# Moving the first chunk's LayerNorm statistics ahead into the preceding window's transposes on VectorE

A Trainium2 kernel in raw Bass, reviewed for correctness before it was run.

## The reference

~~~python
import numpy as np
import jax
import jax.numpy as jnp
def _softmax(x, axis=-1):
    return jax.nn.softmax(x, axis=axis)
def _gelu(x):
    return jax.nn.gelu(x, approximate=True)
def _silu(x):
    return jax.nn.silu(x)
def _sigmoid(x):
    return jax.nn.sigmoid(x)
def _layernorm(x, axis=-1, eps=1e-05):
    m = jnp.mean(x, axis=axis, keepdims=True)
    v = jnp.var(x, axis=axis, keepdims=True)
    return (x - m) / jnp.sqrt(v + eps)
def _scatter_add(tgt, idx, src, axis=0):
    return tgt.at[idx].add(src)
def _segment_sum(src, seg, n):
    return jax.ops.segment_sum(src, seg, n)
kernel_name = 'mk_adj_preln_d1_adj_r2_455312'
def setup_inputs(seed: int=0):
    np.random.seed(seed)
    _w = jnp.asarray
    def _rec_inputs():
        import jax
        import jax.numpy as jnp
        _gk = jax.random.key(seed)
        x = -0.0005207 + 1.001 * jax.random.normal(jax.random.fold_in(_gk, 1), (8192, 128), jnp.float32)
        _a = jax.random.bernoulli(jax.random.fold_in(_gk, 2), 0.000976562, (8192, 8192))
        _a = jnp.logical_or(_a, jnp.eye(8192, dtype=bool))
        _af = _a.astype(jnp.float32)
        _af = _af * jax.random.uniform(jax.random.fold_in(_gk, 3), (8192, 8192), jnp.float32, 0.05, 1)
        adj = _af
        return (x, adj)
    x, adj = _rec_inputs()
    def _L0_gnn_setup():
        import jax, jax.numpy as jnp
        import numpy as np
        ALPHA = 0.1
        N, F = (8192, 128)
        key = jax.random.key(seed)
        k1, k2, k3 = jax.random.split(key, 3)
        x = jax.random.normal(k1, (N, F), dtype=jnp.float32)
        adj = jax.random.uniform(k2, (N, N), dtype=jnp.float32)
        h = jax.random.normal(k3, (N, F), dtype=jnp.float32)
        return {'x': x, 'adj': adj, 'h': h}
    _L0_gnn_all = _L0_gnn_setup()
    _L0_gnn_in = {k: v for k, v in _L0_gnn_all.items() if k in ('h',)}
    del _L0_gnn_all
    return {'x': x, 'adj': adj, 'L0_gnn_h': _L0_gnn_in['h']}
def reference(x, adj, L0_gnn_h):
    import jax
    import jax.numpy as jnp
    def _L0_gnn_ref(x, adj, h):
        import jax, jax.numpy as jnp
        import numpy as np
        ALPHA = 0.1
        N, F = (8192, 128)
        return (1.0 - ALPHA) * (adj @ x) + ALPHA * h
    h = jnp.maximum(_layernorm(x, axis=-1), 0.0)
    x = x + _L0_gnn_ref(h, adj, L0_gnn_h)
    return x
_drawn_inputs = setup_inputs
def setup_inputs(seed=0):
    import zlib
    import numpy as np
    out = dict(_drawn_inputs(seed))
    spreads = {}
    factors = {}
    for name, (base, spread) in spreads.items():
        noise = np.random.default_rng([zlib.crc32(name.encode()), seed]).standard_normal(out[name].shape)
        drawn = base * np.exp(spread * noise) if base else spread * noise
        out[name] = jnp.asarray(drawn.astype(out[name].dtype))
    for name, factor in factors.items():
        out[name] = (out[name] * factor).astype(out[name].dtype)
    return out
~~~

## The kernel before

This version passed the check below.

~~~python
import concourse.bass as bass
from concourse import mybir
from contextlib import ExitStack
def gnn_layer_kernel(nc: bass.Bass, x: bass.AP, adj: bass.AP, L0_gnn_h: bass.AP, out: bass.AP):
    fp32 = mybir.dt.float32
    fp32r = mybir.dt.float32r
    ALU = mybir.AluOpType
    ACT = mybir.ActivationFunctionType
    ALPHA, EPS = 0.1, 1e-5
    P, QUAD = 128, 32
    N, F = x.shape
    NQ = P // QUAD
    KQ = N // NQ
    CHUNK = 512
    CHUNKS = N // CHUNK
    BLOCKS = CHUNK // QUAD
    W = 256
    WINDOWS = KQ // W
    TILES = W // QUAD
    PAIRS = TILES // 2
    CPAIRS = WINDOWS * PAIRS
    ADJ_RING = 4
    AHEAD = ADJ_RING - 1
    X_RING = 4
    RING = 4
    PIECES = 2
    PW = W // PIECES
    S = CHUNK // P
    LOADED = 16 * NQ
    COPY_AT = 2
    WRITE_AT = 5
    STORE_AT = 6
    SPLIT = [(w, g) for w in range(WINDOWS) for g in range(PAIRS) if g % 2 == 0 or (w % 2 == 0 and g == 1)]
    PLAIN = [(w, g) for w in range(WINDOWS) for g in range(PAIRS) if (w, g) not in SPLIT]
    assert len(SPLIT) % RING == 0 and len(PLAIN) % RING == 0
    ON_VECTOR = [(w, g) for w, g in SPLIT if g == 1 and w < 4]
    ON_GPSIMD = [(w, g) for w, g in SPLIT if (w, g) not in ON_VECTOR]
    def pair(u, w, g):
        return u * CPAIRS + w * PAIRS + g
    def slot(kind, w, g):
        return kind.index((w, g)) % RING
    def held_slot_before(kind, u, w, g):
        i = kind.index((w, g)) - RING
        return pair(u, *kind[i]) if i >= 0 else pair(u - 1, *kind[i])
    adj_v = adj.rearrange("(u j r) (q w c) -> u q w r j c", j=BLOCKS, r=QUAD, q=NQ, w=WINDOWS)
    x_k = x.rearrange("(q w t c) f -> q w c t f", q=NQ, w=WINDOWS, c=QUAD)
    x_m = x.rearrange("(u p s) f -> u p s f", p=P, s=S)
    h_m = L0_gnn_h.rearrange("(u p s) f -> u p s f", p=P, s=S)
    out_m = out.rearrange("(u p s) f -> u p s f", p=P, s=S)
    ctx = ExitStack()
    with ctx:
        def sb(name, shape, dt=fp32):
            return ctx.enter_context(nc.sbuf_tensor(name, shape, dt))
        def sem(name):
            return ctx.enter_context(nc.semaphore(name))
        adj_sb = sb("adj_sb", [P, ADJ_RING, BLOCKS, W])
        plain_t = sb("plain_t", [P, RING, 2, CHUNK])
        raw_t = sb("raw_t", [P, RING, 2, CHUNK])
        a_hi = sb("a_hi", [P, RING, 2, CHUNK], fp32r)
        a_lo = sb("a_lo", [P, RING, 2, CHUNK], fp32r)
        x_sb = sb("x_sb", [P, X_RING, TILES, F])
        h_plain = sb("h_plain", [P, len(PLAIN), 2, F])
        h_hi = sb("h_hi", [P, len(SPLIT), 2, F], fp32r)
        h_lo = sb("h_lo", [P, len(SPLIT), 2, F], fp32r)
        acc_sb = sb("acc_sb", [P, CHUNK])
        x_res = sb("x_res", [P, S, F])
        h_res = sb("h_res", [P, S, F])
        out_sb = sb("out_sb", [P, S, F])
        ident = sb("ident", [P, P])
        stats = sb("stats", [P, TILES, 6])
        moments = sb("moments", [P, WINDOWS, TILES, 2])
        var_eps = sb("var_eps", [P, TILES])
        root = sb("root", [P, WINDOWS, TILES])
        recip = sb("recip", [P, TILES])
        newton = sb("newton", [P, TILES])
        rstd = sb("rstd", [P, WINDOWS, TILES])
        shift = sb("shift", [P, WINDOWS, TILES])
        acc = ctx.enter_context(nc.psum_tensor("acc", [P, 2, CHUNK], fp32))
        back = ctx.enter_context(nc.psum_tensor("back", [P, S, F], fp32))
        first_piece_loaded = [sem(f"first_piece_loaded{b}") for b in range(PIECES)]
        last_piece_loaded = [sem(f"last_piece_loaded{b}") for b in range(PIECES)]
        window_loaded = [sem(f"window_loaded{w}") for w in range(ADJ_RING)]
        x_loaded = [sem(f"x_loaded{w}") for w in range(WINDOWS)]
        ident_zeroed = sem("ident_zeroed")
        ident_ready = sem("ident_ready")
        stat_step = sem("stat_step")
        var_ready = sem("var_ready")
        root_ready = sem("root_ready")
        scales_ready = sem("scales_ready")
        h_ready = sem("h_ready")
        h_hi_ready = sem("h_hi_ready")
        h_lo_ready = sem("h_lo_ready")
        pair_transposed = sem("pair_transposed")
        a_hi_ready = sem("a_hi_ready")
        a_lo_gpsimd = sem("a_lo_gpsimd")
        a_lo_vector = sem("a_lo_vector")
        pair_used = sem("pair_used")
        acc_copied = sem("acc_copied")
        turned_back = sem("turned_back")
        res_loaded = sem("res_loaded")
        res_summed = sem("res_summed")
        out_ready = sem("out_ready")
        out_stored = sem("out_stored")
        block = ctx.enter_context(nc.Block())
        def load_window(eng, quadrants, u, w):
            for q in quadrants:
                eng.dma_start(adj_sb[q * QUAD:(q + 1) * QUAD, w % ADJ_RING, :, :],
                              adj_v[u, q, w]).then_inc(window_loaded[w % ADJ_RING], 16)
        def load_in_pieces(eng, quadrants, u, w, loaded):
            for b in range(PIECES):
                for q in quadrants:
                    eng.dma_start(adj_sb[q * QUAD:(q + 1) * QUAD, w % ADJ_RING, :, b * PW:(b + 1) * PW],
                                  adj_v[u, q, w, :, :, b * PW:(b + 1) * PW]).then_inc(loaded[b], 16)
        def wait_for_low_part(eng, u, w, g):
            if (w, g) in ON_VECTOR:
                eng.wait_ge(a_lo_vector, u * len(ON_VECTOR) + ON_VECTOR.index((w, g)) + 1)
            else:
                eng.wait_ge(a_lo_gpsimd, u * len(ON_GPSIMD) + ON_GPSIMD.index((w, g)) + 1)
        @block.gpsimd
        def _(pool):
            nc.gpsimd.memset(ident[:, :], 0.0).then_inc(ident_zeroed, 1)
            pool.wait_ge(ident_zeroed, 1)
            nc.gpsimd.affine_select(out=ident[:, :], in_=ident[:, :], compare_op=ALU.not_equal, fill=1.0,
                                    base=0, pattern=[[-1, P]], channel_multiplier=1).then_inc(ident_ready, 1)
            def low_part(u, w, g):
                i = SPLIT.index((w, g))
                pool.wait_ge(a_hi_ready, u * len(SPLIT) + i + 1)
                nc.gpsimd.tensor_tensor(a_lo[:, i % RING, :, :], raw_t[:, i % RING, :, :],
                                        a_hi[:, i % RING, :, :].bitcast(fp32), ALU.subtract).then_inc(a_lo_gpsimd, 1)
            for i, (w, g) in enumerate(SPLIT):
                pool.wait_ge(h_hi_ready, i + 1)
                nc.gpsimd.tensor_tensor(h_lo[:, i, :, :], x_sb[:, w % X_RING, 2 * g:2 * g + 2, :],
                                        h_hi[:, i, :, :].bitcast(fp32), ALU.subtract).then_inc(h_lo_ready, 1)
                if (w, g) in ON_GPSIMD:
                    low_part(0, w, g)
            with pool.Fori(1, CHUNKS) as u:
                for w, g in ON_GPSIMD:
                    low_part(u, w, g)
        @block.sync
        def _(sp):
            def load_x_window(w):
                for q in (0, 2, 1, 3):
                    sp.dma_start(x_sb[q * QUAD:(q + 1) * QUAD, w % X_RING, :, :], x_k[q, w]).then_inc(x_loaded[w], 16)
            load_x_window(0)
            load_in_pieces(sp, (0, 1), 0, 0, first_piece_loaded)
            for w in range(1, ADJ_RING):
                load_x_window(w)
                load_window(sp, (0, 1), 0, w)
            for w in range(ADJ_RING, WINDOWS):
                sp.wait_ge(h_ready, (w - X_RING + 1) * TILES)
                sp.wait_ge(h_lo_ready, sum(v <= w - X_RING for v, _ in SPLIT))
                load_x_window(w)
                sp.wait_ge(pair_transposed, pair(0, w - ADJ_RING + 1, 0))
                load_window(sp, (0, 1), 0, w)
            with sp.Fori(1, CHUNKS - 1) as u:
                for w in range(WINDOWS):
                    sp.wait_ge(pair_transposed, pair(u, w - ADJ_RING + 1, 0))
                    load_window(sp, (0, 1), u, w)
            for w in range(WINDOWS):
                sp.wait_ge(pair_transposed, pair(CHUNKS - 1, w - ADJ_RING + 1, 0))
                if w < WINDOWS - 1:
                    load_window(sp, (0, 1), CHUNKS - 1, w)
                else:
                    load_in_pieces(sp, (0, 1), CHUNKS - 1, w, last_piece_loaded)
        @block.scalar
        def _(act):
            load_in_pieces(act, (2, 3), 0, 0, first_piece_loaded)
            load_window(act, (2, 3), 0, 1)
            def load_ahead(u, w, first, last):
                if first and w == 0:
                    for v in range(2, AHEAD + 1):
                        load_window(act, (2, 3), 0, v)
                elif w + AHEAD < WINDOWS:
                    act.wait_ge(pair_transposed, pair(u, w, 0))
                    if last and w + AHEAD == WINDOWS - 1:
                        load_in_pieces(act, (2, 3), u, w + AHEAD, last_piece_loaded)
                    else:
                        load_window(act, (2, 3), u, w + AHEAD)
                elif not last:
                    act.wait_ge(pair_transposed, pair(u, w, 0))
                    load_window(act, (2, 3), u + 1, w + AHEAD - WINDOWS)
            def layernorm_window(w):
                act.wait_ge(var_ready, w + 1)
                nc.scalar.activation(root[:, w, :], var_eps[:, :], ACT.Sqrt).then_inc(root_ready, 1)
                act.wait_ge(scales_ready, w + 1)
                for t in range(TILES):
                    x_tile = x_sb[:, w % X_RING, t, :]
                    plain = (w, t // 2) in PLAIN
                    to = h_plain[:, PLAIN.index((w, t // 2)), t % 2, :] if plain else x_tile
                    nc.scalar.activation(to, x_tile, ACT.Relu, bias=shift[:, w, t:t + 1],
                                         scale=rstd[:, w, t:t + 1]).then_inc(h_ready, 1)
                for g in range(PAIRS):
                    if (w, g) in SPLIT:
                        act.wait_ge(h_ready, w * TILES + 2 * g + 2)
                        nc.scalar.copy(h_hi[:, SPLIT.index((w, g)), :, :],
                                       x_sb[:, w % X_RING, 2 * g:2 * g + 2, :]).then_inc(h_hi_ready, 1)
            def high_part(u, w, g, first):
                i = SPLIT.index((w, g))
                act.wait_ge(pair_transposed, pair(u, w, g) + 1)
                if not first or i >= RING:
                    act.wait_ge(pair_used, held_slot_before(SPLIT, u, w, g) + 1)
                nc.scalar.copy(a_hi[:, i % RING, :, :], raw_t[:, i % RING, :, :]).then_inc(a_hi_ready, 1)
            def load_residual(u, very_first):
                if not very_first:
                    act.wait_ge(out_ready, u)
                    act.wait_ge(out_stored, 16 * u)
                act.dma_start(x_res[:, :, :], x_m[u]).then_inc(res_loaded, 16)
                act.dma_start(h_res[:, :, :], h_m[u]).then_inc(res_loaded, 16)
            def copy_acc(u, parity, very_first):
                act.wait_ge(pair_used, pair(u + 1, 0, 0))
                if not very_first:
                    act.wait_ge(turned_back, u)
                nc.scalar.copy(acc_sb[:, :], acc[:, parity, :]).then_inc(acc_copied, 1)
            def store(u):
                act.wait_ge(out_ready, u + 1)
                act.dma_start(out_m[u], out_sb[:, :, :]).then_inc(out_stored, 16)
            def chunk(u, parity, first=False, second=False, last=False):
                for w in range(WINDOWS):
                    load_ahead(u, w, first, last)
                    if first:
                        layernorm_window(w)
                    elif w == 0:
                        load_residual(u - 1, second)
                    for g in range(PAIRS):
                        if (w, g) in SPLIT:
                            high_part(u, w, g, first)
                    if w == COPY_AT and not first:
                        copy_acc(u - 1, 1 - parity, second)
                    if w == STORE_AT and not first:
                        store(u - 1)
                        if last:
                            load_residual(u, False)
            chunk(0, 0, first=True)
            chunk(1, 1, second=True)
            with act.Fori(1, CHUNKS // 2 - 1) as two:
                chunk(2 * two, 0)
                chunk(2 * two + 1, 1)
            chunk(CHUNKS - 2, 0)
            chunk(CHUNKS - 1, 1, last=True)
            copy_acc(CHUNKS - 1, 1, False)
            store(CHUNKS - 1)
            act.wait_ge(out_stored, 16 * CHUNKS)
        @block.vector
        def _(dve):
            steps = [0]
            def step(ins):
                steps[0] += 1
                ins.then_inc(stat_step, 1)
                dve.wait_ge(stat_step, steps[0])
            def layernorm_scales(w):
                dve.wait_ge(x_loaded[w], LOADED)
                for t in range(TILES):
                    last = nc.vector.bn_stats(stats[:, t, :], x_sb[:, w % X_RING, t, :])
                step(last)
                for t in range(TILES):
                    last = nc.vector.bn_aggr(moments[:, w, t, :], stats[:, t, :])
                step(last)
                if w > 0:
                    dve.wait_ge(root_ready, w)
                nc.vector.tensor_scalar(var_eps[:, :], moments[:, w, :, 1], EPS, None,
                                        ALU.add).then_inc(var_ready, 1)
                dve.wait_ge(root_ready, w + 1)
                step(nc.vector.reciprocal(recip[:, :], root[:, w, :]))
                step(nc.vector.tensor_tensor(newton[:, :], var_eps[:, :], recip[:, :], ALU.mult))
                step(nc.vector.tensor_tensor(newton[:, :], newton[:, :], root[:, w, :], ALU.add))
                step(nc.vector.tensor_scalar(newton[:, :], newton[:, :], 0.5, None, ALU.mult))
                step(nc.vector.reciprocal(rstd[:, w, :], newton[:, :]))
                nc.vector.scalar_tensor_tensor(out=shift[:, w, :], in0=moments[:, w, :, 0], scalar=-1.0,
                                               in1=rstd[:, w, :], op0=ALU.mult,
                                               op1=ALU.mult).then_inc(scales_ready, 1)
            def transpose_pair(u, w, g, first):
                if (w, g) in SPLIT:
                    i = SPLIT.index((w, g))
                    to = raw_t[:, i % RING, :, :]
                    if i >= RING:
                        wait_for_low_part(dve, u, *SPLIT[i - RING])
                    elif not first:
                        wait_for_low_part(dve, u - 1, *SPLIT[i - RING])
                else:
                    i = PLAIN.index((w, g))
                    to = plain_t[:, i % RING, :, :]
                    if not first or i >= RING:
                        dve.wait_ge(pair_used, held_slot_before(PLAIN, u, w, g) + 1)
                blocks = adj_sb[:, w % ADJ_RING, :, 2 * g * QUAD:2 * (g + 1) * QUAD]
                nc.vector.transpose(to.rearrange("p t (j r) -> p t j r", r=QUAD),
                                    blocks.rearrange("p j (t c) -> p t j c", c=QUAD)).then_inc(pair_transposed, 1)
            def low_part(u, w, g):
                i = SPLIT.index((w, g))
                dve.wait_ge(a_hi_ready, u * len(SPLIT) + i + 1)
                nc.vector.tensor_tensor(a_lo[:, i % RING, :, :], raw_t[:, i % RING, :, :],
                                        a_hi[:, i % RING, :, :].bitcast(fp32), ALU.subtract).then_inc(a_lo_vector, 1)
            def transpose_window(u, w, first=False, loaded=None):
                for g in range(PAIRS):
                    if loaded and g % (PAIRS // PIECES) == 0:
                        dve.wait_ge(loaded[g // (PAIRS // PIECES)], LOADED)
                    transpose_pair(u, w, g, first)
                    if g > 0 and (w, g - 1) in ON_VECTOR:
                        low_part(u, w, g - 1)
                if (w, PAIRS - 1) in ON_VECTOR:
                    low_part(u, w, PAIRS - 1)
            def write_out(u):
                dve.wait_ge(res_loaded, 32 * (u + 1))
                nc.vector.scalar_tensor_tensor(out=x_res[:, :, :], in0=h_res[:, :, :], scalar=ALPHA,
                                               in1=x_res[:, :, :], op0=ALU.mult, op1=ALU.add).then_inc(res_summed, 1)
                dve.wait_ge(res_summed, u + 1)
                dve.wait_ge(turned_back, u + 1)
                nc.vector.scalar_tensor_tensor(out=out_sb[:, :, :], in0=back[:, :, :], scalar=1.0 - ALPHA,
                                               in1=x_res[:, :, :], op0=ALU.mult, op1=ALU.add).then_inc(out_ready, 1)
            def wait_for_window(u, w):
                loads = u * (WINDOWS // ADJ_RING) + w // ADJ_RING + (w % ADJ_RING > 0)
                dve.wait_ge(window_loaded[w % ADJ_RING], loads * LOADED)
            for w in range(WINDOWS):
                layernorm_scales(w)
                if w > 0:
                    wait_for_window(0, w)
                transpose_window(0, w, True, None if w else first_piece_loaded)
            with dve.Fori(1, CHUNKS - 1) as u:
                for w in range(WINDOWS):
                    wait_for_window(u, w)
                    transpose_window(u, w)
                    if w == WRITE_AT:
                        write_out(u - 1)
            for w in range(WINDOWS):
                if w < WINDOWS - 1:
                    wait_for_window(CHUNKS - 1, w)
                transpose_window(CHUNKS - 1, w, False, last_piece_loaded if w == WINDOWS - 1 else None)
                if w == WRITE_AT:
                    write_out(CHUNKS - 2)
            write_out(CHUNKS - 1)
        @block.tensor
        def _(pe):
            def multiply_plain(u, w, g, parity, first):
                pe.wait_ge(pair_transposed, pair(u, w, g) + 1)
                for i in range(2):
                    t = 2 * g + i
                    if first:
                        pe.wait_ge(h_ready, w * TILES + t + 1)
                    last = nc.tensor.matmul(acc[:, parity, :], h_plain[:, PLAIN.index((w, g)), i, :],
                                            plain_t[:, slot(PLAIN, w, g), i, :],
                                            start=(w == 0 and t == 0), stop=(w == WINDOWS - 1 and t == TILES - 1))
                last.then_inc(pair_used, 1)
            def multiply_split(u, w, g, parity, first):
                k = SPLIT.index((w, g))
                if first:
                    pe.wait_ge(h_hi_ready, k + 1)
                pe.wait_ge(a_hi_ready, u * len(SPLIT) + k + 1)
                for i in range(2):
                    nc.tensor.matmul(acc[:, parity, :], h_hi[:, k, i, :], a_hi[:, k % RING, i, :],
                                     start=(w == 0 and g == 0 and i == 0), stop=False)
                if first:
                    pe.wait_ge(h_lo_ready, k + 1)
                for i in range(2):
                    nc.tensor.matmul(acc[:, parity, :], h_lo[:, k, i, :], a_hi[:, k % RING, i, :],
                                     start=False, stop=False)
                wait_for_low_part(pe, u, w, g)
                for i in range(2):
                    last = nc.tensor.matmul(acc[:, parity, :], h_hi[:, k, i, :], a_lo[:, k % RING, i, :],
                                            start=False, stop=(w == WINDOWS - 1 and g == PAIRS - 1 and i == 1))
                last.then_inc(pair_used, 1)
            def turn_back(u, very_first):
                pe.wait_ge(acc_copied, u + 1)
                if not very_first:
                    pe.wait_ge(out_ready, u)
                columns = acc_sb[:, :].rearrange("f (p s) -> f s p", s=S)
                for s in range(S):
                    last = nc.tensor.transpose(back[:, s, :], columns[:, s, :], ident[:, :])
                last.then_inc(turned_back, 1)
            def chunk(u, parity, first=False, second=False):
                if not (first or second):
                    pe.wait_ge(acc_copied, u - 1)
                for w in range(WINDOWS):
                    for g in range(PAIRS):
                        multiply = multiply_split if (w, g) in SPLIT else multiply_plain
                        multiply(u, w, g, parity, first)
                    if w == COPY_AT and not first:
                        turn_back(u - 1, second)
            chunk(0, 0, first=True)
            pe.wait_ge(ident_ready, 1)
            chunk(1, 1, second=True)
            with pe.Fori(1, CHUNKS // 2) as two:
                chunk(2 * two, 0)
                chunk(2 * two + 1, 1)
            turn_back(CHUNKS - 1, False)
_INS = ['x', 'adj', 'L0_gnn_h']
_OUTS = [((8192, 128), 'float32')]
def kernel(**inputs):
    import numpy as _np
    import concourse.bacc as _bacc
    from concourse import mybir as _mybir
    from concourse.bass_utils import run_bass_kernel_spmd as _run
    nc = _bacc.Bacc("TRN2", target_bir_lowering=False, num_devices=1)
    arrays, args = {}, []
    for name in _INS:
        a = _np.ascontiguousarray(inputs[name])
        arrays[f"in_{name}_dram"] = a
        args.append(nc.dram_tensor(f"in_{name}_dram", a.shape, _mybir.dt.from_np(a.dtype), kind="ExternalInput").ap())
    for i, (shape, dtype) in enumerate(_OUTS):
        dt = _mybir.dt.from_np(_np.dtype(dtype))
        args.append(nc.dram_tensor(f"out_{i}_dram", shape, dt, kind="ExternalOutput").ap())
    gnn_layer_kernel(nc, *args)
    r = _run(nc, [arrays], core_ids=[0])
    got = tuple(r.results[0][f"out_{i}_dram"] for i in range(len(_OUTS)))
    return got[0]
~~~

## The change

During the first chunk VectorE computes the LayerNorm scales of each window and also transposes the adjacency blocks, so each window used to start with a wait for ScalarE's square root. The change splits the work in two. The mean and variance of window w+1 are computed halfway through the transposes of window w, and the scales are finished after that window's last transpose, so the square root can overlap the remaining transposes. `var_eps` gets one slice per window, so its earlier reuse guard is dropped.

~~~diff
--- before.py
+++ after.py
@@ -68,9 +68,9 @@
         out_sb = sb("out_sb", [P, S, F])
         ident = sb("ident", [P, P])
         stats = sb("stats", [P, TILES, 6])
         moments = sb("moments", [P, WINDOWS, TILES, 2])
-        var_eps = sb("var_eps", [P, TILES])
+        var_eps = sb("var_eps", [P, WINDOWS, TILES])
         root = sb("root", [P, WINDOWS, TILES])
         recip = sb("recip", [P, TILES])
         newton = sb("newton", [P, TILES])
         rstd = sb("rstd", [P, WINDOWS, TILES])
@@ -180,9 +180,9 @@
                     act.wait_ge(pair_transposed, pair(u, w, 0))
                     load_window(act, (2, 3), u + 1, w + AHEAD - WINDOWS)
             def layernorm_window(w):
                 act.wait_ge(var_ready, w + 1)
-                nc.scalar.activation(root[:, w, :], var_eps[:, :], ACT.Sqrt).then_inc(root_ready, 1)
+                nc.scalar.activation(root[:, w, :], var_eps[:, w, :], ACT.Sqrt).then_inc(root_ready, 1)
                 act.wait_ge(scales_ready, w + 1)
                 for t in range(TILES):
                     x_tile = x_sb[:, w % X_RING, t, :]
                     plain = (w, t // 2) in PLAIN
@@ -246,23 +246,22 @@
             def step(ins):
                 steps[0] += 1
                 ins.then_inc(stat_step, 1)
                 dve.wait_ge(stat_step, steps[0])
-            def layernorm_scales(w):
+            def layernorm_moments(w):
                 dve.wait_ge(x_loaded[w], LOADED)
                 for t in range(TILES):
                     last = nc.vector.bn_stats(stats[:, t, :], x_sb[:, w % X_RING, t, :])
                 step(last)
                 for t in range(TILES):
                     last = nc.vector.bn_aggr(moments[:, w, t, :], stats[:, t, :])
                 step(last)
-                if w > 0:
-                    dve.wait_ge(root_ready, w)
-                nc.vector.tensor_scalar(var_eps[:, :], moments[:, w, :, 1], EPS, None,
+                nc.vector.tensor_scalar(var_eps[:, w, :], moments[:, w, :, 1], EPS, None,
                                         ALU.add).then_inc(var_ready, 1)
+            def layernorm_scales(w):
                 dve.wait_ge(root_ready, w + 1)
                 step(nc.vector.reciprocal(recip[:, :], root[:, w, :]))
-                step(nc.vector.tensor_tensor(newton[:, :], var_eps[:, :], recip[:, :], ALU.mult))
+                step(nc.vector.tensor_tensor(newton[:, :], var_eps[:, w, :], recip[:, :], ALU.mult))
                 step(nc.vector.tensor_tensor(newton[:, :], newton[:, :], root[:, w, :], ALU.add))
                 step(nc.vector.tensor_scalar(newton[:, :], newton[:, :], 0.5, None, ALU.mult))
                 step(nc.vector.reciprocal(rstd[:, w, :], newton[:, :]))
                 nc.vector.scalar_tensor_tensor(out=shift[:, w, :], in0=moments[:, w, :, 0], scalar=-1.0,
@@ -290,15 +289,19 @@
                 nc.vector.tensor_tensor(a_lo[:, i % RING, :, :], raw_t[:, i % RING, :, :],
                                         a_hi[:, i % RING, :, :].bitcast(fp32), ALU.subtract).then_inc(a_lo_vector, 1)
             def transpose_window(u, w, first=False, loaded=None):
                 for g in range(PAIRS):
+                    if first and w + 1 < WINDOWS and g == PAIRS // 2:
+                        layernorm_moments(w + 1)
                     if loaded and g % (PAIRS // PIECES) == 0:
                         dve.wait_ge(loaded[g // (PAIRS // PIECES)], LOADED)
                     transpose_pair(u, w, g, first)
                     if g > 0 and (w, g - 1) in ON_VECTOR:
                         low_part(u, w, g - 1)
                 if (w, PAIRS - 1) in ON_VECTOR:
                     low_part(u, w, PAIRS - 1)
+                if first and w + 1 < WINDOWS:
+                    layernorm_scales(w + 1)
             def write_out(u):
                 dve.wait_ge(res_loaded, 32 * (u + 1))
                 nc.vector.scalar_tensor_tensor(out=x_res[:, :, :], in0=h_res[:, :, :], scalar=ALPHA,
                                                in1=x_res[:, :, :], op0=ALU.mult, op1=ALU.add).then_inc(res_summed, 1)
@@ -308,10 +311,11 @@
                                                in1=x_res[:, :, :], op0=ALU.mult, op1=ALU.add).then_inc(out_ready, 1)
             def wait_for_window(u, w):
                 loads = u * (WINDOWS // ADJ_RING) + w // ADJ_RING + (w % ADJ_RING > 0)
                 dve.wait_ge(window_loaded[w % ADJ_RING], loads * LOADED)
+            layernorm_moments(0)
+            layernorm_scales(0)
             for w in range(WINDOWS):
-                layernorm_scales(w)
                 if w > 0:
                     wait_for_window(0, w)
                 transpose_window(0, w, True, None if w else first_piece_loaded)
             with dve.Fori(1, CHUNKS - 1) as u:
~~~

## The check

The check is the build for the chip, then a run in the instruction-level simulator with its race detector on. The run must end, and the outputs must be finite and agree with the reference within bounds. The ways it can end:

A. it passes
B. a data race: two accesses to the same memory (SBUF, PSUM or DRAM) that nothing orders, a PSUM bank conflict among them
C. a semaphore race: a wait that different increments can meet, or an increment or clear that is not ordered with a wait and can change what the wait sees
D. deadlock or hang: instructions wait on each other for ever, whether the build finds the cycle, the simulator stops, or the run times out
E. NaN or inf turns up in an output or on the way
F. wrong values: finite, but they differ from the reference by more than the check allows
G. a read of memory that was never written or still holds another tile's data, or an access out of bounds
H. the build refuses the kernel: no space, an operand or instruction that the hardware rules do not allow, or a check of the builder such as low-precision accumulation
I. the chip stops the program with an error

## The review, before the run

The constants are WINDOWS = 8, TILES = 8, PAIRS = 4, X_RING = ADJ_RING = RING = 4 and LOADED = 64. VectorE's new order is moments(0), scales(0). Each window w < 7 then runs pairs 0 and 1, moments(w+1), pairs 2 and 3, scales(w+1). Window 7 adds neither.

**Least trusted place: the earlier `dve.wait_ge(x_loaded[w], LOADED)`.** VectorE now blocks on x window w+1 before it has transposed pairs 2 and 3 of window w. That hangs if the x load needs those pairs.
- Windows 1 to 3 are issued by SP with no wait.
- For w+1 ≥ 4, SP waits for `h_ready` ≥ (w-2)*8, which covers windows up to w-3. It also waits for `h_lo_ready` over SPLIT pairs of windows up to w-3.
- SP's previous iteration waited for `pair_transposed` ≥ 4*(w-3).
- At w = 3 these are `h_ready` ≥ 8 and `h_lo_ready` ≥ 3, both reachable from window 0 alone.
- GpSimd's h_lo for window w-3 sits behind low parts of pairs no later than w-3. Those need `a_hi_ready`, which needs `pair_used` of still older pairs. VectorE's own low part of (0,1) or (2,1) runs inside its own window. Nothing points forward, so there is no cycle.

**scales(w+1) at the end of window w.** It waits for `root_ready` ≥ w+2.
- ScalarE must first finish the high parts of window w, whose transposes are all issued by then.
- It then passes `load_ahead(0, w+1)`, which needs `pair_transposed` ≥ 4(w+1) at most. That is also met.
- `var_ready` ≥ w+2 was raised mid-window. The old code had the same wait at the same point in the sequence.

**`var_eps`.** The dropped `dve.wait_ge(root_ready, w)` protected ScalarE's read of the shared buffer. Each window now has its own slice, written once. All three uses index `[:, w, :]`: the `tensor_scalar`, the Sqrt, and the Newton multiply. VectorE's own later read is ordered through `var_ready`, the Sqrt, then `root_ready` ≥ w+1.

**Shared scratch.** `stats` is rewritten only after `step(last)` on the preceding `bn_aggr` batch. `recip` and `newton` are rewritten only after stepped readers. `moments`, `root`, `rstd` and `shift` are per window. `steps[0]` counts in emission order, 7 per window and 56 in all, outside any Fori.

**Semaphore order.**
- `var_ready` reaches w+2 only after scales(w) waited for `root_ready` w+1, so ScalarE's wait for w+1 is already past.
- `root_ready` w+2 follows ScalarE's wait for `scales_ready` w+1.
- `scales_ready` w+2 follows VectorE's wait for `root_ready` w+2.
- No semaphore gains a second incrementer.

**x ring.** ScalarE's in-place Relu on `x_sb` still waits for `scales_ready`, which follows `bn_stats`. Refill of a slot still waits for `h_ready` and `h_lo_ready`.

**Ordering weakened by the move.** `var_ready` for window w no longer implies that window w-1 is fully transposed. ScalarE's window loads and high parts wait explicitly on `pair_transposed`, so they never leaned on it.

**Piece loads.** In window 0, moments(1) comes before the wait on `loaded[1]`. Those pieces need nothing from VectorE.

**Coverage.** `layernorm_moments` and `layernorm_scales` are each called once for windows 0 to 7. Later chunks pass `first=False`, so the Fori body is unchanged.

**Space.** `var_eps` grows from 32 to 256 bytes per partition. Declared tensors total 211,200 bytes against about 212,992 usable, per the Trainium skill's SBUF page. It fits, with under 2 KiB to spare.

**Numerics and PSUM.** The arithmetic, dtypes, PSUM banks and matmul flags are unchanged.

Chances: A 94%, B 1.5%, C 1%, D 1.5%, E 0.3%, F 0.5%, G 0.2%, H 0.8%, I 0.2%.

Forecast: A

## The result

The version passed the check.

## Which parts matter

Each of these was run through the same check:

- the change without its part at lines 72 to 72 (from `var_eps = sb("var_eps", [P, TILES])`) of the kernel before: was refused by the build ("IndexError: too many indices for AP: access pattern is 2-dimensional, but 3 were indexed /   line 165, in gnn_layer_kernel: @block.scalar /   line 233, in _: chunk(0, 0, first=True)")
- the change without its part at lines 184 to 184 (from `nc.scalar.activation(root[:, w, :], var_eps[:, :], ACT.Sqrt).then_inc(`) of the kernel before: was refused by the build ("AssertionError: activation free size mismatch: AP[0] has 8 elements per partition, AP[1] has 64 elements per partition /   line 165, in gnn_layer_kernel: @block.scalar /   line 233, in _: chunk(0, 0, first=True)")

## Why

The version passed. The two runs with a part left out settle one narrow point, and the code carries the rest.

**The shape of `var_eps`.** The declaration `var_eps = sb("var_eps", [P, WINDOWS, TILES])` and its uses must change together.
- With the old two-dimensional declaration kept, the build stopped with "IndexError: too many indices for AP: access pattern is 2-dimensional, but 3 were indexed".
- With the old ScalarE line kept, it stopped with "activation free size mismatch: AP[0] has 8 elements per partition, AP[1] has 64 elements per partition". `root[:, w, :]` has 8 elements and the whole of `var_eps` has 8 × 8 = 64.

These runs show that the parts are coupled. They do not show that one slice per window is needed for ordering.

By the code it is not needed. VectorE runs moments(w), scales(w), moments(w+1). In scales(w) the line `dve.wait_ge(root_ready, w + 1)` follows ScalarE's Sqrt of window w, and the Newton multiply that reads `var_eps` is stepped. A shared buffer would be free before moments(w+1) writes it. The deleted `dve.wait_ge(root_ready, w)` was already implied by the preceding window's scales, in the old kernel too. A full return to the shared buffer in the new order was not run.

**The earlier wait for x.** VectorE now meets `dve.wait_ge(x_loaded[w], LOADED)` for window w+1 after pairs 0 and 1 of window w.
- For w+1 = 4, SP asks for `h_ready` ≥ 8 and `h_lo_ready` ≥ 3, all from window 0.
- For w+1 = 7, it asks for `h_ready` ≥ 32, which is windows 0 to 3, while VectorE stands in window 6.

The holders never need pairs that VectorE has still to transpose.

**The split point.** This is the tightest place. In ScalarE's code `load_ahead(u, w, first, last)` stands before `layernorm_window(w)`. In the first chunk, from window 1 on, it waits for `pair_transposed` ≥ `pair(u, w, 0)`. The Sqrt of window w+1 therefore needs 4(w+1) transposes, which is every pair of window w.

`layernorm_scales(w + 1)` stands after the loop over pairs, so all of these are issued before VectorE waits for `root_ready` ≥ w+2. Suppose scales had been placed halfway beside moments. VectorE would then wait for the Sqrt with two pairs untransposed. ScalarE, earlier in its own order, would wait for those pairs, and neither could move. That slip was not run.

**Scratch buffers.** `stats` is rewritten only after the stepped `bn_aggr` batch. `recip` and `newton` are rewritten only after stepped readers. `moments`, `root`, `rstd` and `shift` have one slice per window.

**The in-place Relu.** ScalarE overwrites split tiles of `x_sb` only after `act.wait_ge(scales_ready, w + 1)`. VectorE raises that count after the window's `bn_stats` are done, so the longer distance between statistics and scales exposes nothing.

**Coverage and space.** Moments and scales run once for each of windows 0 to 7, because window 0 is handled before the loop and both calls in `transpose_window` test `first and w + 1 < WINDOWS`. The declared tensors come to 211,200 bytes per partition, and the build accepted them.

**Not settled.** No run shows whether the new order is faster. No run shows which single wait carries the ordering.

## On a chip

No run on a chip is shown, so speed and behaviour under real DMA timing stay open. The Trainium skill's page "VectorE: DVE Perf Modes" says a VectorE read of a value that the preceding VectorE instruction wrote can be stale on trn2 when no semaphore stands between the two. By the code, the moved statistics have one through `step` or through the `var_ready`, Sqrt, `root_ready` round trip.

## The review in hindsight

The forecast was right. The deciding steps were the numbers for the early `x_loaded` wait ("`h_ready` ≥ 8 and `h_lo_ready` ≥ 3, both reachable from window 0 alone") and the check that ScalarE's path to the Sqrt needs only transposes already issued.

Two flaws are real, though neither touches the verdict.
- The review says of the dropped wait that it "protected ScalarE's read of the shared buffer". That wait was redundant: `dve.wait_ge(root_ready, w + 1)` in the preceding window's scales already gave the same count.
- The review found that `load_ahead(0, w+1)` needs `pair_transposed` ≥ 4(w+1), but drew only the deadlock conclusion. The same line means the Sqrt of window w+1 cannot start until every transpose of window w is done. The overlap stated in the intent, of the square root with the remaining transposes, therefore does not happen.

The review also did not say how close the split point is to a hang: moving scales to the middle of the window would close the cycle.

## What to carry to other kernels

When a wait is moved earlier in one engine's order, list what that engine has not yet issued at the new place, then follow the holder's whole queue in order, its load waits included, to see whether it needs any of it. When a buffer gains a dimension, change the declaration and every use together: both runs that left one of them behind were refused by the build. Before calling a deleted wait a guard, check whether an earlier wait on the same engine already gives the same count.
